# A change to a kernel

A Trainium2 kernel in Tile. Each change is traced through the code before it is run; then its result is given, and at the end why.

## The kernel

This version passes the check below. Parts that the changes do not touch are left out, as marked.

~~~python
import math
from contextlib import ExitStack
import numpy as np
import concourse.bass as bass
import concourse.tile as tile
from concourse import mybir
from concourse.masks import make_identity
from concourse._compat import with_exitstack
F32 = mybir.dt.float32
BF16 = mybir.dt.bfloat16
U32 = mybir.dt.uint32
AF = mybir.ActivationFunctionType
ALU = mybir.AluOpType
AX = mybir.AxisListType
PSUM = bass.MemoryType.PSUM
P = 128
BANK = 512
# ... lines 18 to 24 left out
def spans(start, stop, step):
    return [(a, min(a + step, stop)) for a in range(start, stop, step)]
@with_exitstack
def gnn_stack(ctx: ExitStack, tc: tile.TileContext, t, out: bass.AP):
    nc = tc.nc
    N, D = t["x"].shape
    assert D == P
    NT = -(-N // P)
    NFULL = N // P
    rows = [min(P, N - i * P) for i in range(NT)]
    adj, adjT = t["adj"], t["adjT"]
    const = ctx.enter_context(tc.tile_pool(name="const", bufs=1))
    keep = ctx.enter_context(tc.tile_pool(name="keep", bufs=1))
    ident = const.tile([P, P], F32, name="ident")
    make_identity(nc, ident)
# ... lines 40 to 56 left out
    if NFULL < NT:
        nc.sync.dma_start(out=x[:rows[-1], NT - 1, :], in_=t["x"][NFULL * P:, :])
    def wide(v, n=D):
        return v[:, :, None].to_broadcast([v.shape[0], v.shape[1], n])
    def over_tiles(r, n=NT, p=P):
        return r[:p, None, :].to_broadcast([p, n, r.shape[1]])
    def groups():
        g = [(a, b, P) for a, b in spans(0, NFULL, BANK // D)]
        if NFULL < NT:
            g.append((NFULL, NT, rows[-1]))
        return g
    class Values:
# ... lines 69 to 78 left out
        def mul(self, a, b):
            return self.tt(a, b, ALU.mult)
# ... lines 81 to 94 left out
        def sqrt(self, a):
            s = self.act(a, AF.Sqrt)
            q = self.mul(a, self.recip(s))
            return self.ts(self.add(s, q), 0.5, ALU.mult)
        def norm(self, sq):
            return self.sqrt(self.ts(sq, TINY * TINY, ALU.max))
        def shrink(self, n):
            return self.ts(self.recip(self.ts(n, TINY, ALU.max)), MAXNORM, ALU.mult, 1.0, ALU.min)
        def artanh_over(self, z):
            zc = self.ts(z, ZMAX, ALU.min)
            q = self.recip(self.ts(zc, -1.0, ALU.mult, 1.0, ALU.add))
            q = self.mul(self.ts(zc, 1.0, ALU.add), q)
            a = self.ts(self.act(q, AF.Ln), 0.5, ALU.mult)
            f = self.mul(a, self.recip(z))
            s = self.mul(z, z)
            p = self.ts(s, 1.0 / 9.0, ALU.mult, 1.0 / 7.0, ALU.add)
# ... lines 111 to 119 left out
    def scaled(dst, src, v):
        nc.vector.tensor_tensor(dst, src, wide(v), op=ALU.mult)
# ... lines 122 to 126 left out
    def normalize(dst, src, st, a, b, V):
        even, odd = st[:, a:b, 1], st[:, a:b, 4]
        d = V.tt(even, odd, ALU.subtract)
        q = V.new(d)
        nc.vector.scalar_tensor_tensor(q, d, 0.25, d, op0=ALU.mult, op1=ALU.mult)
        m = V.tt(st[:, a:b, 2], st[:, a:b, 5], ALU.add)
        nc.vector.scalar_tensor_tensor(q, m, 1.0 / D, q, op0=ALU.mult, op1=ALU.add)
        r = V.recip(V.sqrt(V.ts(q, LN_EPS, ALU.add)))
        mu = V.ts(V.tt(even, odd, ALU.add), 0.5, ALU.mult)
        off = V.new(d)
        nc.vector.scalar_tensor_tensor(off, mu, -1.0, r, op0=ALU.mult, op1=ALU.mult)
        for i in range(a, b):
            c = slice(i - a, i - a + 1)
            if i % 3 == 2:
                nc.scalar.activation(dst[:, i, :], src[:, i, :], AF.Identity, bias=off[:, c], scale=r[:, c])
            else:
                nc.vector.tensor_scalar(dst[:, i, :], src[:, i, :], r[:, c], off[:, c], op0=ALU.mult, op1=ALU.add)
    def resnorm(h, xb, g, st, V):
        st2 = V.pool.tile([P, NT, 6], F32, name=f"{V.tag}_st2")
        for a, b in runs():
            normalize(h, h, st, a, b, V)
            nc.vector.tensor_tensor(h[:, a:b, :], h[:, a:b, :], over_tiles(g, b - a), op=ALU.mult)
# ... lines 149 to 152 left out
    def transposed(dst, src, psum):
        for n, (a, b, r) in enumerate(groups()):
            ps = psum.tile([P, BANK], F32, name="ps")
            for i in range(a, b):
                nc.tensor.transpose(ps[:, (i - a) * P:(i - a) * P + r], src[:r, i, :], ident[:r, :r])
            w = (b - a - 1) * P + r
            (nc.scalar.copy if n % 2 else nc.vector.tensor_copy)(dst[:, a * P:a * P + w], ps[:, :w])
    def linear_T(dst, w, src, psum, bias=None):
        for a, b in spans(0, N, BANK):
            ps = psum.tile([P, BANK], F32, name="ps")
# ... lines 163 to 167 left out
    def sums(dst, a, b, r, terms, psum, bias):
        ps = psum.tile([P, BANK // D, D], F32, name="ps")
        for i in range(a, b):
            for k, (src, w) in enumerate(terms):
                nc.tensor.matmul(ps[:r, i - a, :], src[:, i * P:i * P + r], w,
                                 start=k == 0, stop=k == len(terms) - 1)
        nc.vector.tensor_tensor(dst, ps[:r, :b - a, :], over_tiles(bias, b - a, r), op=ALU.add)
    def linear_rows(dst, terms, psum, bias=None):
        nc.vector.memset(dst[:, NT - 1, :], 0.0)
        for a, b, r in groups():
            ps = psum.tile([P, BANK // D, D], F32, name="ps")
            for i in range(a, b):
                for k, (src, w) in enumerate(terms):
# ... lines 181 to 184 left out
            else:
                nc.vector.tensor_tensor(dst[:r, a:b, :], ps[:r, :b - a, :], over_tiles(bias, b - a, r), op=ALU.add)
    NB = 22
    JB = -(-N // NB)
    NFB = N // JB
    CAP, RG = 5, 25
    NC = P // RG
    LR = NC * RG
    LT = -(-N // LR)
    OV = 16
    EDGE = float(P)
    FP16 = mybir.dt.float16
    D_SCALE, A_SCALE = 2.0 ** 8, 2.0 ** 10
    HALF = P // 2
    HB = 8
    PB = BANK // P
    thirds = spans(0, NB, HB)
    def even(n):
        m = n // 16 * 16
        return [(0, m), (m, n)] if 0 < m < n else [(0, n)]
    with ExitStack() as l0:
        wp = l0.enter_context(tc.tile_pool(name="l0", bufs=1))
        aggT = wp.tile([P, LT * LR], F32, name="aggT")
        msg_s, msg_d = weight("L0_msg_wT", 0), weight("L0_msg_wT", P)
        upd_x, upd_a = weight("L0_upd_wT", 0), weight("L0_upd_wT", P)
        msg_b, msg_br = column("L0_gnn_msg_b"), across("L0_gnn_msg_b")
        upd_b, ln_w, ln_b = across("L0_gnn_upd_b"), across("L0_gnn_ln_w"), across("L0_gnn_ln_b")
        bad_n = wp.tile([1, 1], mybir.dt.int32, name="bad_n")
        with ExitStack() as msg:
            mp = msg.enter_context(tc.tile_pool(name="msg", bufs=1))
            dram = msg.enter_context(tc.tile_pool(name="tables", bufs=1, space=bass.MemoryType.DRAM))
            d_tab = dram.tile([NB * JB, D], F32, name="d_tab")
            s_tab = dram.tile([NT * P, D], F32, name="s_tab")
            sq_tab = dram.tile([2, NT * P, D], FP16, name="sq_tab")
            tri = mp.tile([JB, P], BF16, name="tri")
            one = mp.tile([P, RG], F32, name="one")
            nc.vector.tensor_add(one, ident[:, 0:RG], ident[:, RG:2 * RG])
            for k in range(2, CAP):
                nc.vector.tensor_add(one, one, ident[:, k * RG:(k + 1) * RG])
            same = mp.tile([P, P], FP16, name="same")
            nc.vector.memset(same, 0.0)
            nc.vector.tensor_copy(same[:2 * RG, :CAP * RG].rearrange("p (k i) -> p k i", k=CAP),
                                  one[:2 * RG, None, :].to_broadcast([2 * RG, CAP, RG]))
            nc.vector.tensor_copy(same[HALF:HALF + 2 * RG, :], same[:2 * RG, :])
            own = mp.tile([P, RG], F32, name="own")
            nc.vector.tensor_scalar(own, one, 1.0 / A_SCALE, None, op0=ALU.mult)
            spread = mp.tile([P, NC, 32], F32, name="spread")
            nc.vector.memset(spread, 0.0)
            fold = mp.tile([HALF, 32], F32, name="fold")
            nc.vector.tensor_add(fold, ident[:HALF, :32], ident[:HALF, 32:HALF])
            nc.vector.tensor_copy(spread[:, :, :RG], ident[:, :LR].rearrange("p (c i) -> p c i", c=NC))
            DA = D + RG
            dA = [mp.tile([JB, NB, NC, DA], FP16, name=f"dA{q}") for q in range(2)]
# ... lines 238 to 246 stand in the diff
                    out=trif[:, :JB], in_=trif[:, :JB], compare_op=ALU.is_gt, fill=0.0, base=0,
                    pattern=[[1, JB]], channel_multiplier=-1)
# ... lines 249 to 284 stand in the diff
                nc.gpsimd.memset(v[:, :, :, LR:], 0.0)
            for v in W_all:
                nc.gpsimd.memset(v, 0.0)
            lp = msg.enter_context(tc.tile_pool(name="load", bufs=3))
            ap_ = msg.enter_context(tc.tile_pool(name="rowsof", bufs=3))
            mk = msg.enter_context(tc.tile_pool(name="masks", bufs=2))
            sp = msg.enter_context(tc.tile_pool(name="ranks", bufs=3))
            op_ = msg.enter_context(tc.tile_pool(name="past", bufs=1))
            gp = msg.enter_context(tc.tile_pool(name="fetch", bufs=3))
            vp = msg.enter_context(tc.tile_pool(name="values", bufs=3))
            up = msg.enter_context(tc.tile_pool(name="sums", bufs=2))
            ep = msg.enter_context(tc.tile_pool(name="slots", bufs=5))
            p_misc = msg.enter_context(tc.tile_pool(name="ps_misc", bufs=1, space=PSUM))
            p_slot = msg.enter_context(tc.tile_pool(name="ps_slot", bufs=1, space=PSUM))
            p_out = msg.enter_context(tc.tile_pool(name="ps_out", bufs=1, space=PSUM))
            sl_all = [p_slot.tile([P, 2, BANK], F32, name=f"sl{n}") for n in range(3)]
            for v in sl_all:
# ... lines 302 to 307 stand in the diff
                    self.r = min(P, N - self.r0)
                    self.at, self.mask, self.rk, self.S = ([None for _ in thirds] for _ in range(4))
                    self.ps, self.ar, self.far, self.ix = {}, {}, {}, {}
                def when(self):
                    base = (self.t - 1) * NB
                    yield base + 8, self.load_s
                    for h, (b0, b1) in enumerate(thirds):
                        b = base + b0
                        yield b - 10, lambda h=h: self.load(h)
                        yield b - 1, lambda h=h: self.find(h)
                        at = (1, 3, 5, 7) if b1 - b0 == HB else (1, 2, 4, 5)
                        for n in range(2):
                            m = 2 * h + n
                            yield b + at[n], lambda h=h, n=n: self.rank(h, n)
                            yield b - 5 + 4 * n, lambda m=m: self.load_row(m)
                            yield b + at[2 + n], lambda m=m: self.rank_row(m)
                            yield b + at[2 + n], lambda m=m: self.past(m)
                            yield b + at[2 + n], lambda m=m: self.largest_of(m)
                        yield b + 9, lambda h=h: self.part0(h)
                        yield b + 10, lambda h=h: self.part1(h)
                        for k, wait in enumerate(((12, 13, 14, 15, 16), (8, 8, 9, 11, 11), (14, 15, 16, 17, 18))[h]):
# ... lines 329 to 345 stand in the diff
                        src = sq_tab[q, self.r0:self.r0 + LR, :].rearrange("(c i) d -> i c d", c=NC)
                        for k, (a, e) in enumerate(spans(0, NC, 3)):
                            p = k * HALF + q * RG
                            nc.sync.dma_start(out=self.s3[p:p + RG, :e - a, :], in_=src[:, a:e, :])
                def load(self, h):
                    r0, r = self.r0, self.r
                    a = self.at[h] = lp.tile([JB, HB, P], F32, name="at")
                    b0, b1 = thirds[h]
                    full = min(b1, NFB)
                    if r < P:
                        nc.vector.memset(a, 0.0)
                    elif full < b1:
                        nc.vector.memset(a[:, full - b0, :], 0.0)
                    src = adjT[b0 * JB:full * JB, r0:r0 + r].rearrange("(b p) i -> p b i", p=JB)
                    for p0, p1 in even(JB):
                        nc.sync.dma_start(out=a[p0:p1, :full - b0, :r], in_=src[p0:p1])
                    if full < b1:
                        for p0, p1 in even(N - NFB * JB):
                            nc.sync.dma_start(out=a[p0:p1, full - b0, :r],
                                              in_=adjT[NFB * JB + p0:NFB * JB + p1, r0:r0 + r])
                def find(self, h):
                    n = thirds[h][1] - thirds[h][0]
                    self.mask[h] = mk.tile([JB, HB, P], BF16, name="mask")
                    nc.vector.tensor_scalar(self.mask[h][:, :n, :], self.at[h][:, :n, :], 0.0, None,
                                            op0=ALU.not_equal)
                def rank(self, h, n):
                    if n == 0:
                        self.rk[h] = sp.tile([JB, HB, P], BF16, name="rk")
                    b = slice(n * PB, min((n + 1) * PB, thirds[h][1] - thirds[h][0]))
                    ps = p_misc.tile([P, PB, P], F32, name="ps")[:, :b.stop - b.start, :]
                    nc.tensor.matmul(ps, tri, self.mask[h][:, b, :], start=True, stop=True)
                    nc.scalar.copy(self.rk[h][:, b, :], ps[:JB])
                def group_adj(self, h):
                    n = thirds[h][1] - thirds[h][0]
                    return self.at[h][:, :n, :LR].rearrange("p b (c i) -> p b c i", c=NC)
                def part0(self, h):
                    nc.scalar.activation(dA[0][:, thirds[h][0]:thirds[h][1], :, D:], self.group_adj(h), AF.Copy,
                                         scale=A_SCALE)
                def part1(self, h):
                    b = slice(*thirds[h])
                    nc.vector.scalar_tensor_tensor(dA[1][:, b, :, D:], self.group_adj(h), A_SCALE,
                                                   dA[0][:, b, :, D:], op0=ALU.mult, op1=ALU.subtract)
                def slot(self, h, k):
# ... lines 389 to 391 left out
                    nc.vector.tensor_scalar(
                        self.S[h][:, :n, :, k * RG:(k + 1) * RG],
                        self.rk[h][:, :n, :LR].rearrange("p b (c i) -> p b c i", c=NC), EDGE + k, None,
                        op0=ALU.is_equal)
                def load_row(self, m):
                    b1 = min((m + 1) * PB, NB)
                    n_in = min(b1 * JB, N) - m * PB * JB
                    ar = self.ar[m] = ap_.tile([P, PB, JB], F32, name="ar")
                    if self.r < P:
                        nc.vector.memset(ar, 0.0)
                    elif n_in < (b1 - m * PB) * JB:
                        nc.vector.memset(ar.rearrange("p b j -> p (b j)")[:, n_in:(b1 - m * PB) * JB], 0.0)
                    nc.sync.dma_start(out=ar.rearrange("p b j -> p (b j)")[:self.r, :n_in],
                                      in_=adj[self.r0:self.r0 + self.r, m * PB * JB:m * PB * JB + n_in])
                def rank_row(self, m):
                    ps = self.ps[m] = p_misc.tile([P, PB, P], F32, name="ps")
                    for b in range(m * PB, min((m + 1) * PB, NB)):
                        nc.tensor.matmul(ps[:, b % PB, :JB + 1], self.mask[b // HB][:, b % HB, :], tri[:, :JB + 1],
                                         start=True, stop=True)
                def past(self, m):
                    if m == 0:
                        self.o = op_.tile([P, NB, JB], F32, name="o")
                        self.cand = vp.tile([P, NB // 2, 8], F32, name="cand")
                        self.count = vp.tile([P, NB], F32, name="count")
                    b = slice(m * PB, min((m + 1) * PB, NB))
                    n = b.stop - b.start
                    nc.vector.scalar_tensor_tensor(self.o[:, b, :], self.ps[m][:, :n, :JB], EDGE + CAP,
                                                   self.ar[m][:, :n, :], op0=ALU.is_ge, op1=ALU.mult)
                    nc.vector.tensor_scalar(self.count[:, b], self.ps[m][:, :n, JB], -float(CAP), 0.0,
                                            op0=ALU.add, op1=ALU.max)
                def largest_of(self, m):
                    for b in range(m * PB, min((m + 1) * PB, NB), 2):
                        nc.vector.max(self.cand[:, b // 2, :], self.o[:, b:b + 2, :].rearrange("p b j -> p (b j)"))
                def largest(self):
                    c = self.cand.rearrange("p g e -> p (g e)")
                    self.v = vp.tile([P, OV], F32, name="v")
                    for e in range(0, OV, 8):
                        nc.vector.max(self.v[:, e:e + 8], c)
                        if e + 8 < OV:
                            nc.vector.match_replace(c, self.v[:, e:e + 8], c, 0.0)
                def check(self):
                    some = vp.tile([P, OV], F32, name="some")
                    twin = vp.tile([P, OV], F32, name="twin")
                    n = vp.tile([P, 3], F32, name="n")
                    nc.vector.tensor_scalar(some, self.v, 0.0, None, op0=ALU.is_gt)
                    nc.vector.tensor_tensor(twin[:, 1:], self.v[:, 1:], self.v[:, :OV - 1], op=ALU.is_equal)
                    nc.vector.tensor_tensor(twin[:, 1:], twin[:, 1:], some[:, 1:], op=ALU.mult)
# ... lines 439 to 441 left out
                    nc.vector.tensor_tensor(n[:, 2:3], n[:, 2:3], n[:, 0:1], op=ALU.subtract)
                    nc.vector.tensor_tensor(bad[:, self.t:self.t + 1], n[:, 2:3], n[:, 1:2], op=ALU.add)
                def start_far(self, n):
                    g = self.far[n] = gp.tile([P, 8, D], F32, name="far")
                    nc.sync.dma_start(
                        out=g, in_=s_tab[self.r0:self.r0 + P, :][:, None, :].to_broadcast([P, 8, D]))
                def where(self, n):
                    ix = self.ix[n] = gp.tile([P, 8], U32, name="ix")
                    nc.vector.max_index(ix, self.v[:, n * 8:n * 8 + 8], self.o.rearrange("p b j -> p (b j)"))
                def fetch(self, n):
                    for k in range(8):
                        nc.gpsimd.indirect_dma_start(
                            out=self.far[n][:, k, :], out_offset=None, in_=d_tab[:, :],
                            in_offset=bass.IndirectOffsetOnAxis(ap=self.ix[n][:, k:k + 1], axis=0),
                            compute_op=ALU.add)
                def far_gelu(self, n):
                    nc.scalar.activation(self.far[n], self.far[n], AF.Gelu)
                def far_sum(self, k):
                    w, f = self.v[:, k:k + 1], self.far[k // 8][:, k % 8, :]
                    if k == 0:
                        self.extra = up.tile([P, D], F32, name="extra")
                        nc.vector.tensor_scalar(self.extra, f, w, None, op0=ALU.mult)
                    else:
                        nc.vector.scalar_tensor_tensor(self.extra, f, w, self.extra, op0=ALU.mult, op1=ALU.add)
                def turn(self):
                    ps = self.ps_t = p_misc.tile([P, PB, P], F32, name="ps")[:, :2, :].rearrange("p a b -> p (a b)")
                    a = self.agg
                    nc.tensor.matmul(ps[:, :32 * NC], self.extra, spread.rearrange("p c i -> p (c i)"),
                                     start=True, stop=False)
                    nc.tensor.matmul(ps[:, :P], a[:, 0, :], ident, start=False, stop=False)
                    nc.tensor.matmul(ps[:, P:32 * NC], a[:HALF, 1, :], fold, start=False, stop=True)
                def close(self):
                    nc.scalar.copy(aggT[:, self.r0:self.r0 + LR].rearrange("p (c i) -> p c i", c=NC),
                                   self.ps_t[:, :32 * NC].rearrange("p (c i) -> p c i", c=NC)[:, :, :RG])
                def pick(self, b, sl):
                    h, n = divmod(b, HB)
                    group = [sl[:, c // 3, c % 3 * DA:(c % 3 + 1) * DA] for c in range(NC)]
                    for c in range(NC):
                        for q in range(2):
                            nc.tensor.matmul(group[c], self.S[h][:, n, c, :], dA[q][:, b, c, :],
                                             start=c % 3 == 0 and q == 0, stop=False)
                    for k, (a, e) in enumerate(spans(0, NC, 3)):
                        p = slice(k * HALF, k * HALF + 2 * RG)
                        out = sl[:, k, :(e - a) * DA].rearrange("p (c e) -> p c e", c=e - a)[:, :, :D]
                        nc.tensor.matmul(out, same[p], self.s3[p, :e - a, :], start=False, stop=True)
                def add_up(self, pair):
                    if pair[0][0] == 0:
                        self.acc = p_out.tile([P, 2, D], F32, name="acc")
                    jobs = [(b, g, W, c, c * 32, 0) for b, g, _, W in pair for c in range(4)]
                    jobs += [(b, g, W, 4, b % 2 * 32, 1) for b, g, _, W in pair]
                    for b, g, W, c, q, k in jobs:
                        ends = b == NB - 1 and q >= HALF or b >= NB - 2 and k == 1
                        nc.tensor.matmul(self.acc[q:q + 32, k, :], W[:, c, :], g[:, c, :],
                                         start=b == 0 and k == 0, stop=ends)
                    if pair[-1][0] == NB - 1:
                        self.agg = up.tile([P, 2, D], F32, name="agg")
                        for k, m in ((0, P), (1, HALF)):
                            nc.scalar.activation(self.agg[:m, k, :], self.acc[:m, k, :], AF.Copy,
                                                 accum_out=tot[:m, self.t, k:k + 1])
# ... lines 501 to 507 stand in the diff
                    nc.vector.tensor_tensor(
                        W[:, :, :RG].rearrange("p (k c) i -> p k c i", k=2), columns_of(sl, D, DA),
                        own[:, None, None, :].to_broadcast([P, 2, 3, RG]), op=ALU.mult)
                late = []
                for block in range(LT * NB):
                    i, b = divmod(block, NB)
                    while steps and steps[0][0] < block:
                        steps.pop(0)[2]()
                    sl, W = sl_all[block % len(sl_all)], W_all[block % len(W_all)]
                    R[i].pick(b, sl)
                    g = ep.tile([P, 6, D], F32, name="g")
                    nc.scalar.activation(g.rearrange("p (k c) d -> p k c d", k=2), columns_of(sl, 0, D), AF.Gelu,
                                         scale=1.0 / D_SCALE)
                    if late:
                        weigh(*late[-1])
                    while steps and steps[0][0] == block:
                        steps.pop(0)[2]()
                    late.append((b, g, sl, W))
                    if len(late) == LAG + 2:
                        R[(block - LAG) // NB].add_up(late[:2])
                        late = late[2:]
                weigh(*late[-1])
                R[-1].add_up(late)
                for _, _, step in steps:
                    step()
            most = vp.tile([P, 1], F32, name="most")
            ones = vp.tile([P, 1], F32, name="ones")
            fine = vp.tile([P, LT], F32, name="fine")
            nc.vector.memset(ones, 1.0)
            nc.vector.tensor_tensor(fine, tot[:, :, 0], tot[:, :, 1], op=ALU.add)
            nc.vector.tensor_tensor(fine, fine, fine, op=ALU.is_equal)
            nc.vector.tensor_tensor(bad, bad, fine, op=ALU.subtract)
            nc.vector.tensor_scalar(bad, bad, 1.0, None, op0=ALU.add)
            nc.vector.tensor_reduce(most, bad, AX.X, ALU.add)
            ps = p_misc.tile([P, BANK // P, P], F32, name="ps")
# ... lines 543 to 545 left out
        with tc.If(n_bad > 0), ExitStack() as msg:
            mp = msg.enter_context(tc.tile_pool(name="all", bufs=1))
            ap_ = msg.enter_context(tc.tile_pool(name="adjrows", bufs=2))
            gp = msg.enter_context(tc.tile_pool(name="gelu", bufs=3))
            psum = msg.enter_context(tc.tile_pool(name="ps_l0", bufs=2, space=PSUM))
            pbc = msg.enter_context(tc.tile_pool(name="ps_bc", bufs=2, space=PSUM))
            sel = mp.tile([3 * RG, RG], BF16, name="sel")
            nc.vector.tensor_add(sel, ident[:3 * RG, 0:RG], ident[:3 * RG, RG:2 * RG])
            nc.vector.tensor_add(sel, sel, ident[:3 * RG, 2 * RG:3 * RG])
            xT = mp.tile([P, N], F32, name="xT")
            sT = mp.tile([P, N], F32, name="sT")
            dT = mp.tile([P, N], F32, name="dT")
            transposed(xT, x, psum)
            linear_T(sT, msg_s, xT, psum, bias=msg_b)
            linear_T(dT, msg_d, xT, psum)
            HALF_N = -(-N // 2)
            halves = spans(0, N, HALF_N)
            part = mp.tile([P, N, len(halves)], F32, name="part")
            for g0 in range(0, N, RG):
# ... lines 565 to 570 left out
                for n in (2 * RG, RG):
                    nc.gpsimd.tensor_tensor(a[:n, :], a[:n, :], s[:n, :], op=ALU.subtract)
                    nc.gpsimd.tensor_copy(s[:n, :], a[:n, :])
                for i in range(g0, min(g0 + RG, N)):
                    one = sel[:, i - r0:i - r0 + 1].to_broadcast([3 * RG, P])
                    g = gp.tile([P, N], F32, name="g")
                    nc.scalar.activation(g, dT, AF.Gelu, bias=sT[:, i:i + 1])
                    for h, (b0, b1) in enumerate(halves):
                        bc = pbc.tile([P, HALF_N], F32, name="bc")
                        for c0, c1 in spans(b0, b1, BANK):
                            nc.tensor.matmul(bc[:, c0 - b0:c1 - b0], one, s[:, c0:c1], start=True, stop=True)
                        nc.vector.scalar_tensor_tensor(
                            g[:, b0:b1], g[:, b0:b1], 1.0, bc[:, :b1 - b0], op0=ALU.mult, op1=ALU.mult,
                            accum_out=part[:, i, h:h + 1])
            nc.vector.tensor_add(aggT[:, :N], part[:, :, 0], part[:, :, 1])
        xT = l0.enter_context(tc.tile_pool(name="l0x", bufs=1)).tile([P, N], F32, name="xT")
        with tc.tile_pool(name="ps_xT", bufs=4, space=PSUM) as psum:
            transposed(xT, x, psum)
        with ExitStack() as upd:
            rp = upd.enter_context(tc.tile_pool(name="upd", bufs=1))
            psum = upd.enter_context(tc.tile_pool(name="ps_upd", bufs=4, space=PSUM))
# ... lines 592 to 595 left out
            nc.gpsimd.tensor_tensor(xb, x, over_tiles(ln_b), op=ALU.add)
            nc.vector.memset(h[:, NT - 1, :], 0.0)
            for a, b, r in groups():
                g = h[:r, a:b, :]
                sums(g, a, b, r, [(xT, upd_x), (aggT, upd_a)], psum, upd_b)
# ... lines 601 to 604 left out
    with ExitStack() as l1:
        wp = l1.enter_context(tc.tile_pool(name="l1", bufs=1))
        stream = l1.enter_context(tc.tile_pool(name="adj1", bufs=3))
        xT = wp.tile([P, N], F32, name="xT")
        qT = wp.tile([P, N], F32, name="qT")
        mT = wp.tile([P, N], F32, name="mT")
        aggT = wp.tile([P, N], F32, name="aggT")
# ... lines 612 to 615 left out
        msg_bc, msg_br = column("L1_gnn_b_msg"), across("L1_gnn_b_msg")
        gate_b = across("L1_gnn_gate_bias")
        upd_b, gamma, beta = across("L1_gnn_b_upd"), across("L1_gnn_ln_gamma"), across("L1_gnn_ln_beta")
        with ExitStack() as pre:
            psum = pre.enter_context(tc.tile_pool(name="ps_pre1", bufs=2, space=PSUM))
            wT = []
            for w in (w_q, w_k):
                ps = psum.tile([P, BANK], F32, name="ps")
                nc.tensor.transpose(ps[:, :P], w, ident)
                wT.append(wp.tile([P, P], F32, name=f"wT{len(wT)}"))
                nc.vector.tensor_copy(wT[-1], ps[:, :P])
            w_qk = wp.tile([P, P], F32, name="w_qk")
            ps = psum.tile([P, BANK], F32, name="ps")
            nc.tensor.matmul(ps[:, :P], wT[0], wT[1], start=True, stop=True)
            nc.vector.tensor_copy(w_qk, ps[:, :P])
            for a, b, r in groups():
                c = slice(a * P, (b - 1) * P + r)
                n = c.stop - c.start
                ps = psum.tile([P, BANK], F32, name="ps")
                for i in range(a, b):
                    nc.tensor.transpose(ps[:, (i - a) * P:(i - a) * P + r], x[:r, i, :], ident[:r, :r])
                nc.scalar.copy(xT[:, c], ps[:, :n])
                ps = psum.tile([P, BANK], F32, name="ps_m")
                nc.tensor.matmul(ps[:, :n], w_msg, xT[:, c], start=True, stop=True)
                nc.scalar.activation(mT[:, c], ps[:, :n], AF.Identity, bias=msg_bc)
                ps = psum.tile([P, BANK], F32, name="ps_q")
                nc.tensor.matmul(ps[:, :n], w_qk, mT[:, c], start=True, stop=True)
                nc.vector.tensor_copy(qT[:, c], ps[:, :n])
                sums(mrow[:r, a:b, :], a, b, r, [(xT, w_msg)], psum, msg_br)
            nc.gpsimd.tensor_tensor(xb, x, over_tiles(beta), op=ALU.add)
        with ExitStack() as att:
            gp = att.enter_context(tc.tile_pool(name="gates", bufs=2))
            pacc = att.enter_context(tc.tile_pool(name="ps_agg1", bufs=1, space=PSUM))
            plog = att.enter_context(tc.tile_pool(name="ps_log", bufs=2, space=PSUM))
            acc = pacc.tile([P, N], F32, name="acc")
            for j, r in enumerate(rows):
                at = stream.tile([P, N], F32, name="at")
                nc.sync.dma_start(out=at[:r, :], in_=adjT[j * P:j * P + r, :])
                w = gp.tile([P, N], F32, name="w")
                for a, b in spans(0, N, BANK):
                    lg = plog.tile([P, BANK], F32, name="lg")
                    nc.tensor.matmul(lg[:r, :b - a], mT[:, j * P:j * P + r], qT[:, a:b], start=True, stop=True)
                    nc.scalar.activation(w[:r, a:b], lg[:r, :b - a], AF.Sigmoid, bias=gate_b[:r, :],
                                         scale=1.0 / math.sqrt(D))
                nc.vector.tensor_mul(w[:r, :], w[:r, :], at[:r, :])
                nc.vector.tensor_mul(w[:r, :], w[:r, :], at[:r, :])
                for a, b in spans(0, N, BANK):
                    nc.tensor.matmul(acc[:, a:b], mrow[:r, j, :], w[:r, a:b], start=j == 0, stop=j == NT - 1)
            for a, b in spans(0, N, BANK):
                nc.vector.tensor_copy(aggT[:, a:b], acc[:, a:b])
        with ExitStack() as upd:
            rp = upd.enter_context(tc.tile_pool(name="upd1", bufs=1))
            psum = upd.enter_context(tc.tile_pool(name="ps_upd1", bufs=4, space=PSUM))
# ... lines 669 to 672 left out
            for a, b, r in groups():
                g = h[:r, a:b, :]
                sums(g, a, b, r, [(xT, upd_x), (aggT, upd_a)], psum, upd_b)
# ... lines 676 to 679 left out
    with ExitStack() as l2:
        wp = small
        dram = ctx.enter_context(tc.tile_pool(name="l2d", bufs=1, space=bass.MemoryType.DRAM))
# ... lines 683 to 692 left out
        def mobius_add(dst, a, y, sumv, aa, yy, tmp, V):
# ... lines 694 to 696 left out
            ba = V.ts(aa, -1.0, ALU.mult, 1.0, ALU.add)
            by = V.ts(yy, -1.0, ALU.mult, 1.0, ALU.add)
# ... lines 699 to 703 left out
        pairs = l2.enter_context(ExitStack())
# ... lines 705 to 712 left out
        nc.vector.tensor_scalar(off, ident, -1.0, 1.0, op0=ALU.mult, op1=ALU.add)
        with ExitStack() as pre:
            pp = pre.enter_context(tc.tile_pool(name="pre2", bufs=1))
            psum = pre.enter_context(tc.tile_pool(name="ps_pre2", bufs=4, space=PSUM))
            W = Values(pp, "w2_")
            xT = pp.tile([P, N], F32, name="xT")
            h = pp.tile([P, NT, D], F32, name="h")
            u = pp.tile([P, NT, D], F32, name="u")
            tmp = pp.tile([P, NT, D], F32, name="tmp")
            sv = pp.tile([P, NT, D], F32, name="sv")
            yb = pp.tile([P, NT, D], F32, name="yb")
# ... lines 724 to 726 left out
            transposed(xT, x, psum)
# ... lines 728 to 730 left out
            linear_rows(u, [(xT, w_T)], psum)
# ... lines 732 to 738 left out
            bsq = pp.tile([P, D], F32, name="bsq")
# ... lines 740 to 745 left out
            by = pp.tile([P, D], F32, name="by")
            nc.vector.tensor_scalar(by, bias, bk, None, op0=ALU.mult)
            nc.vector.tensor_copy(yb, over_tiles(by))
# ... lines 749 to 752 left out
            nc.vector.tensor_scalar(bv, x2, -1.0, 1.0, op0=ALU.mult, op1=ALU.add)
            rb = W.recip(bv)
            nc.vector.tensor_tensor(X0, W.ts(x2, 1.0, ALU.add), rb, op=ALU.mult)
            scaled(X, h, W.ts(rb, 2.0, ALU.mult))
            f = W.artanh_over(W.norm(x2))
            score = []
            for w in (att_l, att_r):
                nc.vector.tensor_tensor(tmp, h, over_tiles(w), op=ALU.mult)
                score.append(W.mul(f, W.rowsum(tmp)))
            sl = W.ts(score[0], att_b, ALU.add)
            nc.vector.tensor_copy(sr, score[1])
            prod = [pp.tile([P, NT, KP], F32, name=f"prod{k}") for k in range(2)]
            part = pp.tile([P, NT], BF16, name="part")
# ... lines 766 to 768 left out
            for q in range(3):
                nc.vector.tensor_copy(part, rest)
                for n in range(3):
                    nc.vector.tensor_copy(prod[0][:, :, 3 * q + n], part)
                    nc.vector.tensor_scalar(prod[1][:, :, 3 * n + q], part, -1.0, None, op0=ALU.mult)
                rest = W.tt(rest, part, ALU.subtract)
            transposed(XT, X, psum)
            jobs = [(slB, P, lambda i, r: sl[:r, i:i + 1].to_broadcast([r, P]))]
            jobs += [(aux[k], KP, lambda i, r, k=k: prod[k][:r, i, :]) for k in range(2)]
            for dst, m, src in jobs:
                for n, (a, b, r) in enumerate(groups()):
                    ps = psum.tile([P, BANK], F32, name="ps")
                    for i in range(a, b):
                        nc.tensor.transpose(ps[:m, (i - a) * P:(i - a) * P + r], src(i, r), ident[:r, :r])
                    w = (b - a - 1) * P + r
                    (nc.scalar.copy if n % 2 else nc.vector.tensor_copy)(dst[:, a * P:a * P + w], ps[:m, :w])
# ... lines 785 to 787 left out
        assert all(b - a <= 3 * BANK for a, b in halves)
        G = 3
        V0T = wp.tile([P, 2, BANK], F32, name="V0T")
        nc.vector.memset(V0T, 0.0)
        with ExitStack() as att:
# ... lines 793 to 797 left out
            pacc = att.enter_context(tc.tile_pool(name="ps_acc2", bufs=1, space=PSUM))
            pg = att.enter_context(tc.tile_pool(name="ps_g", bufs=4, space=PSUM))
            class Pair:
                acc = {}
                def __init__(self, hf, j):
                    self.hf, self.j, self.r = hf, j, rows[j]
# ... lines 804 to 814 left out
                def gram(self, on_vector):
                    self.m = self.new(pm, "m")
                    for a, b in spans(0, self.w, BANK):
                        ps = pg.tile([P, BANK], F32, name="ps")[:self.r, :b - a]
# ... lines 819 to 821 left out
                        if on_vector:
                            nc.vector.tensor_scalar(self.m[:, a:b], ps, -1.0, 0.0, op0=ALU.mult, op1=ALU.max)
                        else:
                            nc.scalar.activation(self.m[:, a:b], ps, AF.Relu, scale=-1.0)
# ... lines 826 to 831 left out
                def sinh(self):
                    nc.vector.scalar_tensor_tensor(self.u, self.u, LESS_ONE, self.r_, op0=ALU.add, op1=ALU.mult)
# ... lines 834 to 843 left out
                def times_d(self):
                    nc.vector.scalar_tensor_tensor(self.m, self.m, DMAX, self.w_, op0=ALU.min, op1=ALU.mult)
                def over_sinh(self):
                    nc.vector.tensor_mul(self.m, self.m, self.r_)
                def add_up(self):
                    first, last = self.j == 0, self.j == NT - 1
                    if first:
                        Pair.acc = (pacc.tile([P, 3 * BANK], F32, name="accV"),
                                    pacc.tile([P, BANK], F32, name="accO"))
                    accV, accO = Pair.acc
                    pieces = spans(0, self.w, BANK)
                    for a, b in pieces:
                        nc.tensor.matmul(accV[:, a:b], X[:self.r, self.j, :], self.m[:, a:b], start=first, stop=last)
                    for k, (a, b) in enumerate(pieces):
                        nc.tensor.matmul(accO[32 * k:32 * k + 1, :b - a], X0[:self.r, self.j:self.j + 1],
                                         self.m[:, a:b], start=first, stop=last)
                    if last:
                        VT = pr.tile([P, HW], F32, name="r")[:, :self.w]
                        for k, (a, b) in enumerate(pieces):
                            copy = nc.scalar.copy if k % 2 else nc.vector.tensor_copy
                            copy(VT[:, a:b], accV[:, a:b])
                            copy(V0T[32 * k:32 * k + 1, self.hf, :b - a], accO[32 * k:32 * k + 1, :b - a])
# ... lines 866 to 870 left out
            with tc.manual_schedule():
                for v in trio(0):
                    v.load()
                for step in range(-1, len(trios) + 1):
                    now, after, done = trio(step), trio(step + 1), trio(step - 1)
# ... lines 876 to 881 left out
                    if step < 0:
# ... lines 883 to 887 left out
                    if step >= 0:
# ... lines 889 to 909 left out
                    gram(trio(step + 2), 0)
                    for v in now:
                        v.over_sinh()
    HELD = min(NT, 10)
    held = ctx.enter_context(tc.tile_pool(name="adj3", bufs=1))
    kept = {}
    with ExitStack() as fin:
        fp = fin.enter_context(tc.tile_pool(name="fin2", bufs=1))
        V = Values(fp, "v2_")
        psum = fin.enter_context(tc.tile_pool(name="ps_fin2", bufs=3, space=PSUM))
# ... lines 920 to 931 left out
        for a, b, r in groups():
            ps = psum.tile([P, BANK // D, D], F32, name="ps")
            for i in range(a, b):
                nc.tensor.transpose(ps[:r, i - a, :], VT[:, i * P:i * P + r], ident)
            nc.vector.tensor_copy(u[:r, a:b, :], ps[:r, :b - a, :])
        for hf, (c0, c1) in enumerate(halves):
            ps = psum.tile([P, BANK // P, P], F32, name="ps")
            for n in range(BANK // P):
                nc.tensor.transpose(ps[:, n, :], V0T[:, hf, n * P:(n + 1) * P], ident)
            n_t = -(-(c1 - c0) // P)
            for k in range(0, n_t, BANK // P):
                m = min(BANK // P, n_t - k)
# ... lines 944 to 947 left out
        nc.vector.tensor_tensor(tmp, h, u, op=ALU.mult)
        kh = V.tt(V.rowsum(tmp), V0, ALU.subtract)
        scaled(u, u, V.ts(bv, 0.5, ALU.mult))
# ... lines 951 to 972 left out
    with ExitStack() as l3:
        wp = l3.enter_context(tc.tile_pool(name="l3", bufs=1))
        STREAM = 3
        stream = l3.enter_context(tc.tile_pool(name="adj3s", bufs=STREAM))
        pacc = l3.enter_context(tc.tile_pool(name="ps_acc3", bufs=1, space=PSUM))
        psum = l3.enter_context(tc.tile_pool(name="ps_l3", bufs=2, space=PSUM))
# ... lines 979 to 988 left out
        def neighbours(src, order, have):
            acc = pacc.tile([P, N], F32, name="acc")
            for n, j in enumerate(order):
                r = rows[j]
                at = have.get(j)
                if at is None:
                    at = last[j] = stream.tile([P, N], F32, name="at")
                    nc.sync.dma_start(out=at[:r, :], in_=adjT[j * P:j * P + r, :])
                for a, b in spans(0, N, BANK):
                    nc.tensor.matmul(acc[:, a:b], src[:r, j, :], at[:r, a:b], start=n == 0, stop=n == NT - 1)
            return acc
        def swish(acc, then):
            for n, (a, b, r) in enumerate(reversed(groups())):
                c = slice(a * P, (b - 1) * P + r)
                (nc.scalar.copy if n % 2 else nc.vector.tensor_copy)(nT[:, c], acc[:, c])
                g = x1[:r, a:b, :]
                sums(g, a, b, r, [(nT, w3)], psum, b3)
                nc.scalar.activation(gate[:r, a:b, :], g, AF.Sigmoid)
                nc.vector.tensor_tensor(g, g, gate[:r, a:b, :], op=ALU.mult)
                then(a, b)
        far = list(range(HELD, NT))
        last = {}
        acc = neighbours(x, mixed(list(range(HELD)), far), kept)
        swish(acc, lambda a, b: None)
        back = far[::-1]
# ... lines 1014 to 1020 left out
        for a, b in reversed(runs()):
# ... lines 1022 to 1025 left out
            if m < b:
                nc.sync.dma_start(out=out[m * P:, :], in_=x[:rows[-1], m, :])
# ... lines 1028 to 1049 left out
~~~

## The check

Each version is built for the chip and then run in the instruction-level simulator with its race detector on. The run must end, and the outputs must be finite and agree with the reference within bounds. A version can fail by a data race, a semaphore race, a deadlock, NaN or inf, wrong values, a read of memory that it has not written, or a refusal by the build. The simulator fills memory that was never written with NaN and refuses most reads of bytes that still belong to an earlier tile. Tile gives a tile its slot at its first write; tiles of one tag take their slots in the order in which the code first writes them, while other ready work may be reordered; a deadlock over slots is found when the kernel is built.

## Change 1, to the kernel above

~~~diff
--- before.py
+++ after.py
@@ -238,9 +238,7 @@
             bad = mp.tile([P, LT], F32, name="bad")
             tot = mp.tile([P, LT, 2], F32, name="tot")
             nc.gpsimd.memset(tot, 0.0)
-            with ExitStack() as pre:
-                pp = pre.enter_context(tc.tile_pool(name="pre0", bufs=1))
-                psum = pre.enter_context(tc.tile_pool(name="ps_pre0", bufs=4, space=PSUM))
+            with tc.tile_pool(name="pre0", bufs=1) as pp:
                 trif = pp.tile([JB, P], F32, name="trif")
                 nc.vector.memset(trif, 1.0)
                 nc.gpsimd.affine_select(
@@ -249,36 +247,6 @@
                 nc.vector.scalar_tensor_tensor(
                     trif[:, :JB], ident[:JB, :JB], EDGE, trif[:, :JB], op0=ALU.mult, op1=ALU.add)
                 nc.vector.tensor_copy(tri, trif)
-                xT = pp.tile([P, N], F32, name="xT")
-                s = pp.tile([P, NT, D], F32, name="s")
-                d = pp.tile([JB, NB, D], F32, name="d")
-                s_q = [pp.tile([P, NT, D], FP16, name=f"s_q{q}") for q in range(2)]
-                transposed(xT, x, psum)
-                def halves_of(hi, lo, v, scale):
-                    nc.scalar.activation(hi, v, AF.Copy, scale=scale)
-                    nc.vector.scalar_tensor_tensor(lo, v, scale, hi, op0=ALU.mult, op1=ALU.subtract)
-                nc.vector.memset(d[:, NB - 1, :], 0.0)
-                nc.vector.memset(s[:, NT - 1, :], 0.0)
-                blocks = [(a, b, JB) for a, b in spans(0, NFB, BANK // D)]
-                if NFB < NB:
-                    blocks.append((NFB, NB, N - NFB * JB))
-                for n, (a, b, r) in enumerate(blocks):
-                    ps = psum.tile([P, BANK // D, D], F32, name="ps")
-                    for i in range(a, b):
-                        nc.tensor.matmul(ps[:r, i - a, :], xT[:, i * JB:i * JB + r], msg_d, start=True, stop=True)
-                    (nc.scalar.copy if n % 2 else nc.vector.tensor_copy)(d[:r, a:b, :], ps[:r, :b - a, :])
-                    halves_of(dA[0][:, a:b, 0, :D], dA[1][:, a:b, 0, :D], d[:, a:b, :], D_SCALE)
-                    for v in dA:
-                        nc.vector.tensor_copy(v[:, a:b, 1:, :D],
-                                              v[:, a:b, 0:1, :D].to_broadcast([JB, b - a, NC - 1, D]))
-                for p0, p1 in even(JB):
-                    nc.sync.dma_start(out=d_tab.rearrange("(b p) d -> p b d", p=JB)[p0:p1], in_=d[p0:p1])
-                for a, b, r in groups():
-                    sums(s[:r, a:b, :], a, b, r, [(xT, msg_s)], psum, msg_br)
-                    halves_of(s_q[0][:, a:b, :], s_q[1][:, a:b, :], s[:, a:b, :], D_SCALE)
-                for q in range(2):
-                    nc.sync.dma_start(out=sq_tab[q].rearrange("(n p) d -> p n d", p=P), in_=s_q[q])
-                nc.sync.dma_start(out=s_tab.rearrange("(n p) d -> p n d", p=P), in_=s)
             S_all = [mp.tile([JB, HB, NC, P], FP16, name=f"S{n}") for n in range(3)]
             W_all = [mp.tile([P, 6, 32], F32, name=f"W{n}") for n in range(5)]
             for v in S_all:
@@ -302,6 +270,59 @@
                 nc.vector.memset(v, 0.0)
             def columns_of(sl, a, b):
                 return sl[:, :, :3 * DA].rearrange("p k (c e) -> p k c e", c=3)[:, :, :, a:b]
+            xT = aggT
+            def turn_x():
+                for n, (a, b) in enumerate(spans(0, NT, 4)):
+                    ps = sl_all[n // 2][:, n % 2, :]
+                    for i in range(a, b):
+                        r = rows[i]
+                        nc.tensor.transpose(ps[:, (i - a) * P:(i - a) * P + r], x[:r, i, :], ident[:r, :r])
+                    w = min(b * P, N) - a * P
+                    (nc.scalar.copy if n % 2 else nc.vector.tensor_copy)(xT[:, a * P:a * P + w], ps[:, :w])
+            def prepare(n):
+                b0, b1 = 4 * n, min(4 * n + 4, NB)
+                ps = sl_all[(n + 1) % 3].rearrange("p k (b d) -> p k b d", d=D)
+                d = ep.tile([P, 6, D], F32, name="g")[:JB, :b1 - b0, :]
+                if N < b1 * JB:
+                    nc.vector.memset(d, 0.0)
+                for b in range(b0, b1):
+                    r = min(JB, N - b * JB)
+                    nc.tensor.matmul(ps[:r, 0, b - b0, :], xT[:, b * JB:b * JB + r], msg_d, start=True, stop=True)
+                    if r < JB:
+                        nc.vector.tensor_copy(d[:r, b - b0, :], ps[:r, 0, b - b0, :])
+                full = min(b1, NFB) - b0
+                nc.vector.tensor_copy(d[:, :full, :], ps[:JB, 0, :full, :])
+                hi, lo = (v[:, b0:b1, :, :D] for v in dA)
+                nc.scalar.activation(hi, d[:, :, None, :].to_broadcast([JB, b1 - b0, NC, D]), AF.Copy, scale=D_SCALE)
+                nc.vector.scalar_tensor_tensor(lo[:, :, 0, :], d, D_SCALE, hi[:, :, 0, :], op0=ALU.mult,
+                                               op1=ALU.subtract)
+                nc.gpsimd.tensor_copy(lo[:, :, 1:, :], lo[:, :, 0:1, :].to_broadcast([JB, b1 - b0, NC - 1, D]))
+                rows_of_d = d_tab.rearrange("(b p) d -> p b d", p=JB)
+                for p0, p1 in even(JB):
+                    nc.sync.dma_start(out=rows_of_d[p0:p1, b0:b1, :], in_=d[p0:p1])
+                room = gp.tile([P, 8, D], F32, name="far")
+                a0, a1 = 4 * n, min(4 * n + 4, NT)
+                s = room[:, :a1 - a0, :]
+                if N < a1 * P:
+                    nc.vector.memset(s, 0.0)
+                for a, b, r in groups():
+                    if a0 <= a < a1:
+                        for i in range(a, b):
+                            nc.tensor.matmul(ps[:r, 1, i - a0, :], xT[:, i * P:i * P + r], msg_s, start=True, stop=True)
+                        nc.vector.tensor_tensor(s[:r, a - a0:b - a0, :], ps[:r, 1, a - a0:b - a0, :],
+                                                over_tiles(msg_br, b - a, r), op=ALU.add)
+                parts = room[:, 4:, :].rearrange("p i d -> p (i d)").bitcast(FP16)
+                parts = parts.rearrange("p (q i d) -> p q i d", q=2, d=D)[:, :, :a1 - a0, :]
+                nc.scalar.activation(parts[:, 0], s, AF.Copy, scale=D_SCALE)
+                nc.vector.scalar_tensor_tensor(parts[:, 1], s, D_SCALE, parts[:, 0], op0=ALU.mult, op1=ALU.subtract)
+                for q in range(2):
+                    nc.sync.dma_start(out=sq_tab[q, a0 * P:a1 * P, :].rearrange("(n p) d -> p n d", p=P),
+                                      in_=parts[:, q])
+                nc.sync.dma_start(out=s_tab[a0 * P:a1 * P, :].rearrange("(n p) d -> p n d", p=P), in_=s)
+            def preparation():
+                yield -NB - 9, turn_x
+                for n, b in enumerate((-24, -14, -10, -6, -2, 2)):
+                    yield b, lambda n=n: prepare(n)
             class Rows:
                 def __init__(self, t):
                     self.t, self.r0 = t, t * LR
@@ -329,17 +350,19 @@
                             yield b + wait, lambda h=h, k=k: self.slot(h, k)
                     b = base + NB
                     yield b, self.largest
+                    yield b + 6, self.check
+                    for n in range(OV // 8):
+                        yield b + 1 + n * 2, lambda n=n: self.where(n)
+                    if self.t == 0:
+                        b += 4
                     for n in range(OV // 8):
                         yield b - 1 + n * 9, lambda n=n: self.start_far(n)
-                        yield b + 1 + n * 2, lambda n=n: self.where(n)
                         yield b + 2 + n * 9, lambda n=n: self.fetch(n)
                         yield b + 15 + n * 13, lambda n=n: self.far_gelu(n)
                         for k in range(8):
                             yield b + 17 + n * 13 + k // 2, lambda n=n, k=k: self.far_sum(n * 8 + k)
-                    yield b + 6, self.check
-                    b = base + 2 * NB + 14
-                    yield b, self.turn
-                    yield b, self.close
+                    yield b + 36, self.turn
+                    yield b + 36, self.close
                 def load_s(self):
                     self.s3 = up.tile([P, 3, D], FP16, name="s3")
                     for q in range(2):
@@ -501,7 +524,7 @@
             LAG = 3
             assert NC == 5 and NB % 2 == 0
             R = [Rows(i) for i in range(LT)]
-            steps = sorted(((g, n, step) for n, (g, step) in enumerate(x for v in R for x in v.when())),
+            steps = sorted(((g, n, step) for n, (g, step) in enumerate(x for v in [preparation(), *(v.when() for v in R)] for x in v)),
                            key=lambda x: x[:2])
             with tc.manual_schedule():
                 def weigh(b, g, sl, W):
~~~

### Trace

**Step 1. Hunks.**
- H1: pool `ps_pre0` goes; `pre0` holds only `trif`.
- H2: the block that fills `d_tab`, `s_tab`, `sq_tab` and `dA[..., :D]` goes, with its `xT`, `s`, `d`, `s_q`.
- H3: `xT = aggT`, `turn_x`, `prepare(n)` and `preparation` arrive. They touch all `sl_all` banks, tag `g` (5 slots), tag `far` (3 slots), the three tables and `dA`.
- H4: `check` and `where` are yielded earlier in `when`. For `t == 0` the far steps move by 4 blocks, and `turn`/`close` become `b + 36`.
- H5: `preparation()` is put before the rows in `steps`.

**Step 2. Sizes.** N is not printed. `NB = 22` and `sl_all[n // 2]` need NT <= 24. For hand runs take N = 2708: JB = 124, NFB = 21, NT = 22, last row tile 20 rows, LT = 22, `aggT` width 2750 >= N. Another N changes these numbers and the tails.

**Step 3. Order of the new steps.** Blocks run from 0, and `while steps[0][0] < block` first drains every negative key. Row 0 has base = -22. Its `load(0)` has key -32 and needs only `adjT`. Then come `turn_x` (-31), `prepare(0)` (-24), `prepare(1)` (-14), then -10, -6, -2, and `prepare(5)` at 2. At the tie on -14, `preparation()` is enumerated first.

**Step 4. Does every reader follow its writer?**
- `pick(b)` on row 0 reads `dA[q][:, b, c, :]`. `prepare(0..4)` covers b = 0..19 before block 0. b = 20, 21 come from `prepare(5)` in block 2, read at block 20.
- `load_s` of row 0 (-14) reads `sq_tab` rows 0..124; `prepare(0)` wrote 0..511. Row 1 loads at block 8, after all six.
- `start_far(0)` of row 0: b = 0 + 4, key 3, after 2. `fetch(0)` has key 6, and the whole `d_tab` is written. Unshifted, `start_far` would be at -1, but it reads `s_tab` rows 0..127 only; unshifted `fetch` at 2 would follow `prepare(5)` in the tie. Either way the order holds.
- The tables are Tile's DRAM tiles, so DMA write then DMA read gets a semaphore. The Trainium skill's DMA page demands exactly such a wait, since one queue gives no order.

**Step 5. `turn_x`.** Spans (0,4) … (20,22), six of them: `sl_all[0..2]`, halves 0 and 1. Four 128-column transposes fill 512 columns, one bank. In the last, i = 20 gives 128 columns and i = 21 gives 20; w = 2708 - 2560 = 148, all written. Vector and Scalar copies alternate on different banks. The memsets of `sl_all` precede in program order.

**Step 6. `prepare(0)`, `d`.** `ps` is `sl_all[1]` as [P,2,4,128]. Four matmuls fill half 0 at 124 partitions. `full = 4`, and the copy fills `d`. Each `start=True` clears bits of the bank but not data, and nothing accumulates, so earlier columns survive. `hi` is [124,4,5,128] from a broadcast of `d`: partition plus three free dimensions, like `part0`. `lo[:, :, 0, :]` follows, then GpSimd copies to c = 1..4. Both operands are SBUF, so GpSimd may do it. Its cores read their own partitions.

`prepare(5)`: b0, b1 = 20, 22; N < 2728, so `d` is zeroed. b = 21 has r = 104 and is copied alone; `full = 1` copies b = 20. No stale PSUM row is read.

**Step 7. The `s` half.** `room` is [P,8,128]. Its first four rows are `s`. The last four are 512 fp32, hence 1024 fp16 = 2 x 4 x 128. The two do not overlap. At n = 5, a0 = 20, a1 = 22: memset of two rows, then groups (20,21,128) and (21,22,20). Both lie in [20,22). `parts[:, :, :2]` is written before its DMA. `s_tab` is filled to row 2816; row 21 reads 2625..2752. No unwritten row is left.

**Step 8. Can `prepare(5)` hurt a live `sl`?** It takes `sl_all[6 % 3] = sl_all[0]` inside block 2. Block 0 used it; its gelu ran in block 0 and `weigh` in block 1, from `late[-1]`. Block 2 uses `sl_all[2]`; block 3 picks into `sl_all[0]` later. Free.

What does it leave? `pick` never writes half 1, columns 306..458, which `columns_of` reads. That area was zero; now it holds leftovers of `s` products. They reach `g[:, 5, :]` and `W[:, 5, :]`. `add_up` uses c in 0..3 and 4 only. The leftovers are finite and are never summed. On the partition side, `prepare` may leave leftovers of `turn_x`, also finite.

**Step 9. Slots of `g`.** d0..d4 end before block 0. The order then is g0, g1, g2, d5, g3, g4. When g4 is first written, `late` holds 0..3, and `add_up` of 0 and 1 is issued only after. Is there a fifth slot? d5's last accessors, its DMAs to `d_tab`, are issued in block 2, so its slot comes back to the free pool once they have finished, and nothing from g4 on is needed for that. Were slots handed out strictly in rotation, g4 would draw g0's; the described scheduler allocates from a free pool. Thereafter the peak is five, as without d5.

**Step 10. Slots of `far` and others.** Row 0: far0 3..24, far1 12..37. Row 1: far0 21..42, far1 30..55. Row 2: far0 43. Blocks 21..24 hold three, 30..37 hold three, and 43 holds two. Fits 3. `ix`: keys 1 and 3 for row 0, used at 6 and 15; the next is at 23. `extra`: row 0 lives 21..40, row 1 39..58, row 2 from 61: two. `agg` of row 0 appears near block 24 and row 1's near 46; `turn` at 40 reads row 0's. `v` of row 0 is needed to 37 while row 2's comes at 44, with three slots.

**Step 11. `o`, one slot.** `where` of row 0 stays at keys 1 and 3; row 1's `past(0)` is at 0 + 5. Had `where` moved with the other steps, its second key would be 7 and meet the new `o`. The yields stand before `b += 4`, so this closes.

**Step 12. `aggT` as `xT`.** Last read in block 2; first `close` in block 40. `turn` and `close` have adjacent numbers, so the single `ps` slot sees no step between them. The fallback and update parts rebind `xT` only after all steps have been called. The comprehension's `x` does not leak into `turn_x`.

**Step 13. Space and engines.** PSUM: `ps` 1 + `sl` 6 + `acc` 1 = 8 banks. SBUF shrinks in `pre0`. `d` and `room` fit their tags' size. The one builder call not settled here is `.bitcast(FP16)` on a merged contiguous slice: last step 1, even offset.

**Step 14. Weighing.** No fault was found. The riskiest access is `prepare(5)` among live blocks: `sl_all[0]` is closed by `weigh(*late[-1])` in block 1, and the `g` slot by d5's DMA issued before g4. Small doubts remain over slot policy and the bitcast. The forecast is a pass.

Verdict before the run: it passes the check (chance of passing: 84 in 100).

### Result

The version passed the check. It also gave the right result on a Trainium2 chip.

## Why change 1 passed

A near version deadlocked:

~~~text
DeadlockException: Deadlock detected!
Tile o_613 (needed by I-616, InstTensorScalarPtr from kernel.py::440) is waiting for a slot of tag 'o' (without tag= or offset=, a tile's tag is its name) of pool 'past' (bufs=1); all of that tag's slots are held by o_268.
Tile ps_703 (needed by I-704, InstMatmult from kernel.py::431) is waiting for a slot of tag 'ps' (without tag= or offset=, a tile's tag is its name) of pool 'ps_misc' (bufs=1); all of that tag's slots are held by ps_608.
If the tiles on a line above must be live at the same time, raise bufs= for their tag or give some of them another tag.
  line 1068, in kernel: with tile.TileContext(nc) as tc:
~~~

From that version to this one:

~~~diff
--- before.py
+++ after.py
@@ -282,5 +282,5 @@
             def prepare(n):
                 b0, b1 = 4 * n, min(4 * n + 4, NB)
-                ps = sl_all[n % 3].rearrange("p k (b d) -> p k b d", d=D)
+                ps = sl_all[(n + 1) % 3].rearrange("p k (b d) -> p k b d", d=D)
                 d = ep.tile([P, 6, D], F32, name="g")[:JB, :b1 - b0, :]
                 if N < b1 * JB:
@@ -352,9 +352,10 @@
                     yield b, self.largest
                     yield b + 6, self.check
+                    for n in range(OV // 8):
+                        yield b + 1 + n * 2, lambda n=n: self.where(n)
                     if self.t == 0:
                         b += 4
                     for n in range(OV // 8):
                         yield b - 1 + n * 9, lambda n=n: self.start_far(n)
-                        yield b + 1 + n * 2, lambda n=n: self.where(n)
                         yield b + 2 + n * 9, lambda n=n: self.fetch(n)
                         yield b + 15 + n * 13, lambda n=n: self.far_gelu(n)
~~~

The tightest place is the only slot of `o`, in pool `past` with `bufs=1`. Row 0's `where(1)` is its last reader. In this version the two `where` yields stand before `b += 4`, so with b = 0 their keys are 1 and 3. Row 1 has base 0, and its `past(0)` writes the next `o` at key 5, after both.

In the near version the yields came after `b += 4`, which gave keys 5 and 7. `where(0)` was enumerated before `past(0)` at the tie on 5, but `where(1)` came after it. The message fits: `o_613` waits for the slot held by `o_268`. `ps_608` is likely the tile of row 1's `rank_row(0)`, whose reader is that stuck `past(0)`. `ps_703` is likely the next matmul tile in `ps_misc`. The rule comes from the message together with the issue order in the code.

The pair also differs in `sl_all[(n + 1) % 3]`. With `n % 3`, `prepare(5)` in block 2 would overwrite `sl_all[2]` before block 3 calls `weigh` on it. Now it takes `sl_all[0]`, weighed in block 1. The old index would likely give wrong values; not run, since the near version never built.

The trace in hindsight. The forecast was right. Step 11 decided it: it set row 0's `where` at keys 1 and 3 against row 1's `past(0)` at 5, and named the displaced key 7 that the near version really had. Step 8 closed the other differing line, block 0's `sl` being weighed in block 1 before `prepare(5)`.

The keys, slot lifetimes, 8 PSUM banks and tails recount correctly for N = 2708, but that N is an assumption, since the shape is not printed.

The pass settles the doubts of steps 9 and 13: slot policy did not block `g4`, and `bitcast(FP16)` builds. Step 14 ranked `prepare(5)` as the riskiest access, while the near run failed at `o`, which step 11 had covered.

To carry over. When steps of one row are delayed in a hand-ordered schedule, compare the new key of the last reader of each `bufs=1` tile with the key of the next row's first write. When a step borrows a rotating buffer, check that its last pending reader is already issued.
